# A change to a kernel

A Trainium2 kernel in raw Bass. Each change is traced through the code before it is run; then its result is given, and at the end why.

## The inputs

The reference program's inputs, by name, type and shape:

~~~text
L0_attn_a_x: float32 [2, 1024, 128]
L0_attn_a_Wq: float32 [3, 128, 128]
L0_attn_a_bq: float32 [3, 128]
L0_attn_a_Wk: float32 [3, 128, 128]
L0_attn_a_bk: float32 [3, 128]
L0_attn_a_Wv: float32 [3, 128, 128]
L0_attn_a_bv: float32 [3, 128]
L0_attn_a_Wo: float32 [3, 128, 128]
L0_attn_a_bo: float32 [3, 128]
L0_attn_a_ln_g: float32 [3, 128]
L0_attn_a_ln_b: float32 [3, 128]
L0_attn_a_Wout: float32 [128, 384]
L0_attn_a_bout: float32 [128]
L0_attn_a_ln2_g: float32 [128]
L0_attn_a_ln2_b: float32 [128]
L0_attn_b_Wqkv: float32 [128, 384]
L0_attn_b_Wout: float32 [128, 128]
L0_ffn_Wqkv: float32 [6, 128, 3072]
L0_ffn_q_scale: float32 [6, 64]
L0_ffn_k_scale: float32 [6, 64]
L0_ffn_Wo: float32 [6, 1024, 128]
L0_ffn_ln_g: float32 [6, 128]
L0_ffn_ln_b: float32 [6, 128]
L0_ffn_W1: float32 [6, 128, 682]
L0_ffn_b1: float32 [6, 682]
L0_ffn_W2: float32 [6, 341, 128]
L0_ffn_b2: float32 [6, 128]
~~~

## The kernel

This version passes the check below. Parts that the changes do not touch are left out, as marked.

~~~python
from contextlib import ExitStack
import numpy as np
import concourse.bass as bass
from concourse import mybir
F32 = mybir.dt.float32
BF16 = mybir.dt.bfloat16
ALU = mybir.AluOpType
ACT = mybir.ActivationFunctionType
AX = mybir.AxisListType
P = 128
BATCH, SEQ = 2, 1024
TOK = BATCH * SEQ
HEADS, HD = 16, 8
QT = SEQ // P
QUADS = HEADS // 4
SCALES = 3
DEPTH = 6
TILES = BATCH * QT
LH, LD = 16, 64
INNER = LH * LD
WIN = 32
# ... lines 22 to 26 left out
CH = 512
# ... lines 28 to 73 left out
def build(nc, t, out, scratch):
    with ExitStack() as ctx:
# ... lines 76 to 78 left out
        def sem(name):
            if name not in names:
                names[name] = ctx.enter_context(nc.semaphore(name))
            return names[name]
        ps = ctx.enter_context(nc.psum_tensor("ps", [P, 8, CH], F32))
        res = sb("res", [P, TOK])
        ident = sb("ident", [P, P])
# ... lines 86 to 95 left out
        out_done = sem("out_done")
# ... lines 97 to 195 left out
        at = [0]
# ... lines 197 to 210 left out
        def causal(kind):
# ... lines 212 to 267 left out
            with ExitStack() as local:
                def lb(name, shape, dt=F32):
                    return sb(f"{kind}_{name}", shape, dt, local)
# ... lines 271 to 382 left out
                with nc.Block() as block:
# ... lines 384 to 425 left out
                        def next_weights(u):
                            if not 2 <= u < U:
                                return
                            sp.wait_ge(side_free, order["value", u - 2, 1] + 1)
                            load_unit(sp, u)
# ... lines 431 to 447 left out
                    def _(pe):
# ... lines 449 to 492 left out
                        def values(g, k, part):
                            if not 0 <= g < 4 * U:
                                return
                            G = 4 * u0 + g
# ... lines 497 to 572 left out
                    def _(dve):
# ... lines 574 to 584 left out
                        def gather_maxima(g):
                            if not 0 <= g < 4 * U:
                                return
                            G = 4 * u0 + g
                            dve.wait_ge(s1_free, len(FIRST) * (G + 1))
                            nc.vector.tensor_reduce(nm[:], pm[:, g % 2, :, :], AX.X, ALU.max, negate=True).then_inc(gathered, 1)
                        def beside(what, u, x):
# ... lines 592 to 619 left out
                            elif what == "maxima":
                                G = 4 * u0 + u
# ... lines 622 to 667 left out
                    def _(act):
# ... lines 669 to 678 left out
                        def take_out(g, c):
# ... lines 680 to 682 left out
                            G = 4 * u0 + g
# ... lines 684 to 740 left out
                    def _(pool):
                        def split_maxima(g):
                            G = 4 * u0 + g
# ... lines 744 to 763 left out
                        def quad_values(g):
# ... lines 765 to 767 left out
                            G = 4 * u0 + g
# ... lines 769 to 782 left out
        def layers(call):
            with ExitStack() as local:
                def lb(name, shape, dt=F32):
                    return sb(f"l{call}_{name}", shape, dt, local)
# ... lines 787 to 795 stand in the diff
                gcols = lb("gcols", [P, 3])
                base = lb("base", [P, 4, QT, LD])
                tab = lb("tab", [P, 4, QT, LD])
# ... lines 799 to 810 left out
                mx = lb("mx", [P, LH])
                pe_ = lb("pe", [P, LH, 2 * WIN])
                pn = lb("pn", [P, LH, 2 * WIN])
# ... lines 814 to 821 stand in the diff
                rdev = lb("rdev", [P, 4])
                gl = lb("gl", [P, 3, CH])
                hh = lb("hh", [P, 3, CH])
# ... lines 825 to 847 stand in the diff
                    sp.dma_start(wqk[:, INNER:2 * INNER], t["lWqkv"][bass.ds(L, 1), :, INNER:2 * INNER]).then_inc(IN["wk_in"], 16)
                def load_scales(sp, L):
# ... lines 850 to 857 stand in the diff
                    sp.dma_start(gcols[:, 0:2], t["lgb"][bass.ds(L, 1)]).then_inc(IN["w1_in"], 16)
                def load_w2(sp, L):
                    sp.dma_start(w2[:, 0:2, :], t["lW2"][bass.ds(L, 1), 0:2 * P, :].rearrange("a (g p) o -> p (a g) o", p=P)).then_inc(IN["w2_in"], 16)
                    sp.dma_start(w2[0:85, 2, :], t["lW2"][bass.ds(L, 1), 2 * P:HID, :].rearrange("a p o -> p (a o)")).then_inc(IN["w2_in"], 16)
                    sp.dma_start(gcols[:, 2:3], t["lb2"][bass.ds(L, 1)].rearrange("a (p n) -> p (a n)", n=1)).then_inc(IN["w2_in"], 16)
                def table(pool, a):
                    full = sc[:, a, :].unsqueeze(1).to_broadcast([P, QT, LD])
                    nc.gpsimd.tensor_tensor(tab[:, 2 * a, :, :], base[:, 2 * a, :, :], full, ALU.mult).then_inc(N["tables_done"], 1)
                    for lo, hi in ((0, 32), (32, 0)):
                        part = sc[:, a, hi:hi + 32].unsqueeze(1).to_broadcast([P, QT, 32])
                        nc.gpsimd.tensor_tensor(tab[:, 2 * a + 1, :, lo:lo + 32], base[:, 2 * a + 1, :, lo:lo + 32], part, ALU.mult).then_inc(N["tables_done"], 1)
                with nc.Block() as block:
                    @block.sync
                    def _(sp):
                        sp.dma_start(base[:, :, :, :], t["rot"]).then_inc(lin, 16)
                        sp.dma_start(lmask[:, :, :], t["lmask"]).then_inc(lin, 16)
                        load_scales(sp, 0)
# ... lines 875 to 880 stand in the diff
                    def _(dve):
# ... lines 882 to 887 stand in the diff
                            return
# ... lines 889 to 902 left out
                BEFORE = range(-4, 7)
                TURNS = range(7, 23)
                def tiles_to(final):
                    return TILES if final else 2 * TILES
# ... lines 907 to 909 left out
                def columns(c):
                    return c % 4 // 2, WIN + (c % 2) * CH
# ... lines 912 to 933 stand in the diff
                            done = after(L)
                            tiles = tiles_to(final)
                            def project_qk(t, a):
                                if not 0 <= t < tiles:
                                    return
                                if t % TILES == 0:
# ... lines 940 to 951 stand in the diff
                                                               src[:, x * P:(x + 1) * P], ident[:])
                                last.then_inc(N[what + "_turned"], 1)
                            def scores_may_start(t):
# ... lines 955 to 958 left out
                                pe.wait_ge(*done("k_placed", t + 1))
# ... lines 960 to 971 stand in the diff
                                        scores_may_start(t - 1)
                                    last = nc.tensor.transpose(ps[:, 2 + x // 4, (x % 4) * P:(x % 4 + 1) * P],
                                                               qkn[:, 0, x * P:(x + 1) * P], ident[:])
                                last.then_inc(N["q_turned"], 1)
# ... lines 976 to 981 left out
                            def transpose_p(t):
                                if not 0 <= t < tiles:
# ... lines 984 to 1003 stand in the diff
                                if t + 1 >= tiles:
                                    scores_may_start(t)
                                for h in range(LH):
                                    e = 64 * (h % 2)
                                    for w in range(4):
                                        last = nc.tensor.matmul(
                                            ps[32 * w:32 * w + 32, 4 + h % 2, (h // 2) * 64:(h // 2 + 1) * 64],
                                            qt_[e:e + 64, t % 2, h // 2, 32 * w:32 * w + 32],
# ... lines 1012 to 1075 stand in the diff
                                    return
                                pe.wait_ge(*done("g_read", 2 * c + 2))
                                if c:
                                    pe.wait_ge(*done("h_done", 3 * c))
                                u, o = columns(c)
                                nc.tensor.matmul(ps[:, 7, :], mean_w[:], xb[:, u, o:o + CH], start=True, stop=True).then_inc(N["mean_ready"], 1)
                            def ln_variance(i):
                                c = chunk_at(i, 6, final)
# ... lines 1084 to 1091 stand in the diff
                            def ln_spread(i):
                                c = chunk_at(i, 7, final)
# ... lines 1094 to 1101 left out
                            def gate(i):
                                for g in range(3):
# ... lines 1104 to 1106 left out
                                    if g == 0:
                                        pe.wait_ge(*done("xn_done", c + 1))
# ... lines 1109 to 1116 stand in the diff
                                    c = chunk_at(i, 7 + g, final)
                                    if c is not None:
                                        pe.wait_ge(*done("gelu_done", 3 * c + g + 1))
                                        hidden(c, g, 0, "a_ready")
                            def output(i):
# ... lines 1122 to 1126 left out
                                pe.wait_ge(IN["w2_in"], 48 * (L + first + c // 4 + 1))
                                pe.wait_ge(*done("h_done", 3 * c + 3))
                                for g, (h0, w) in enumerate(HCH):
# ... lines 1130 to 1154 stand in the diff
                            last = nc.tensor.matmul(ps[:, 4 + x, :], identb[:], lmask[:, 0, :].unsqueeze(1).to_broadcast([P, 8, 2 * WIN]), start=True, stop=True)
                        last.then_inc(written, 1)
# ... lines 1157 to 1161 left out
                    def _(act):
                        def program(L, turns, final):
                            done = after(L)
                            tiles = tiles_to(final)
# ... lines 1166 to 1170 left out
                                nc.scalar.activation(sq[:, a, :].rearrange("p (x n) -> p x n", x=2), ps[:, 0:2, :], ACT.Square).then_inc(N["qk"[a] + "_squared"], 1)
                            def place_mask(t):
# ... lines 1173 to 1180 stand in the diff
                                    act.wait_ge(written, call + 1)
                                nc.scalar.activation(ps[:, 4:6, :].rearrange("p e (g j) -> p (e g) j", j=2 * WIN),
                                                     lmask[:, t % QT, :].unsqueeze(1).to_broadcast([P, LH, 2 * WIN]), ACT.Copy).then_inc(N["mask_placed"], 1)
# ... lines 1184 to 1189 left out
                            def place_k(t):
# ... lines 1191 to 1201 left out
                                for x in range(2):
                                    ins = nc.scalar.activation(kt_[:, 4 * x:4 * x + 4, WIN + r * P:WIN + (r + 1) * P],
                                                               ps[:, 2 + x, :].rearrange("p (g n) -> p g n", n=P), ACT.Copy)
                                ins.then_inc(N["k_placed"], 1)
                            def place_p(t):
# ... lines 1207 to 1247 stand in the diff
                                    return
                                act.wait_ge(*done("centred", c + 1))
# ... lines 1250 to 1262 left out
                            def gelu(i):
                                for g in range(3):
# ... lines 1265 to 1269 left out
                                    if c:
# ... lines 1271 to 1294 stand in the diff
                        program(DEPTH - 1, TURNS, True)
                    @block.gpsimd
                    def _(pool):
                        def program(L, turns, final):
                            done = after(L)
                            tiles = tiles_to(final)
                            def turned(t, a):
                                return (turned_k if a else turned_q)[t % 2]
                            def add_rotated(t, a):
                                if not 0 <= t < tiles:
                                    return
                                pool.wait_ge(*done("qk"[a] + "_read", t + 1))
                                nc.gpsimd.tensor_tensor(turned(t, a), turned(t, a), rs[:, a, :], ALU.add).then_inc(N["qk"[a] + "_rotated"], 1)
                            def scale_to_unit(t, a):
                                if not 0 <= t < tiles:
                                    return
                                pool.wait_ge(*done("qk"[a] + "_rotated", t + 1))
                                pool.wait_ge(*done("rn_done", t + 1))
                                pool.wait_ge(*done("qk"[a] + "_turned", t))
                                nc.gpsimd.tensor_tensor(qkn[:, a, :].rearrange("p (h d) -> p h d", d=LD),
                                                        turned(t, a).rearrange("p (h d) -> p h d", d=LD),
                                                        rn[:, a, :].unsqueeze(2).to_broadcast([P, LH, LD]), ALU.mult).then_inc(N["qk"[a] + "_unit"], 1)
                            def normalise(t):
                                if not 0 <= t < tiles:
                                    return
                                pool.wait_ge(*done("rl_done", t + 1))
                                pool.wait_ge(*done("p_turned", t))
                                nc.gpsimd.tensor_tensor(pn[:, :, :], pe_[:, :, :], rl[:].unsqueeze(2).to_broadcast([P, LH, 2 * WIN]), ALU.mult).then_inc(N["p_done"], 1)
                            def next_table(t, a):
                                if t != TILES - 1 or final:
                                    return
                                pool.wait_ge(IN["sc_in"], 32 * (L + first + 2))
                                pool.wait_ge(*done("qk"[a] + "_read", TILES))
                                table(pool, a)
                            for i in turns:
                                add_rotated(i + 3, 1)
                                next_table(i + 3, 1)
                                normalise(i + 1)
                                scale_to_unit(i + 3, 0)
                                scale_to_unit(i + 3, 1)
                                add_rotated(i + 4, 0)
                                next_table(i + 4, 0)
# ... lines 1337 to 1341 left out
                    def _(dve):
                        def program(L, turns, final):
                            done = after(L)
                            tiles = tiles_to(final)
                            def rotate_qk(t, a):
# ... lines 1347 to 1358 left out
                                for lo, hi in ((0, 32), (32, 0)):
                                    ins = nc.vector.tensor_tensor(dsin[:, :, lo:lo + 32], src[:, :, hi:hi + 32],
# ... lines 1361 to 1387 left out
                            def sums(t):
                                if not 0 <= t < tiles:
                                    return
                                dve.wait_ge(*done("exp_done", t + 1))
# ... lines 1392 to 1409 stand in the diff
                                    return
                                dve.wait_ge(*done("g_ready", n + 1))
# ... lines 1412 to 1421 left out
                                nc.vector.tensor_tensor(lnx[:], xb[:, u, o:o + CH], ps[:, 7, :], ALU.subtract).then_inc(N["centred"], 1)
# ... lines 1423 to 1451 left out
                            def stream(i):
# ... lines 1453 to 1456 left out
                                if c == 0:
                                    dve.wait_ge(IN["w2_in"], 48 * (L + first + 1))
                                dve.wait_ge(*done("w2_ready", c + 1))
                                nc.vector.scalar_tensor_tensor(xa[0:64, u, o:o + CH], ps[0:64, 7, :], gcols[0:64, 2:3], xb[0:64, u, o:o + CH], ALU.add, ALU.add)
# ... lines 1461 to 1467 stand in the diff
                                subtract_maxima(i + 1)
                                sum_qk(i + 3, 1)
                                sums(i + 1)
                                rotate_qk(i + 4, 0)
# ... lines 1472 to 1478 stand in the diff
                        program(0, BEFORE, False)
                        with dve.Fori(0, DEPTH - 1) as L:
# ... lines 1481 to 1515 left out
    for i, part in enumerate(parts(slopes)):
# ... lines 1517 to 1519 left out
    half = np.arange(0, LD, 2, dtype=f)
# ... lines 1521 to 1540 left out
def arrays(inputs):
    g = {k.replace("L0_", ""): np.asarray(v) for k, v in inputs.items()}
    def tr(a):
        return np.ascontiguousarray(np.swapaxes(a, -1, -2))
# ... lines 1545 to 1551 stand in the diff
            b1[:, 0:w, half, n] = g["ffn_b1"][:, half * HID + h0:half * HID + h0 + w]
    d = {"x": tr(g["attn_a_x"].reshape(TOK, P)),
         "WqT": tr(g["attn_a_Wq"]), "WkT": tr(g["attn_a_Wk"]), "WvT": tr(g["attn_a_Wv"]), "WoT": tr(g["attn_a_Wo"]),
         "bq": g["attn_a_bq"], "bk": g["attn_a_bk"], "bv": g["attn_a_bv"], "bo": g["attn_a_bo"],
# ... lines 1556 to 1562 stand in the diff
    return {**d, **constants()}
# ... lines 1564 to 1576 left out
~~~

## The check

Each version is built for the chip and then run in the instruction-level simulator with its race detector on. The run must end, and the outputs must be finite and agree with the reference within bounds. A version can fail by a data race, a semaphore race, a deadlock, NaN or inf, wrong values, a read of memory that it has not written, or a refusal by the build. The simulator fills memory that was never written with NaN and refuses most reads of bytes that still belong to an earlier tile.

## Change 1, to the kernel above

~~~diff
--- before.py
+++ after.py
@@ -787,9 +787,8 @@
                 xa = lb("xa", [P, BATCH, XW_COLS])
                 xb = lb("xb", [P, BATCH, XW_COLS])
                 wqk = lb("wqk", [P, 2 * INNER])
-                wvt = lb("wvt", [P, LH // 2, P])
+                wv = lb("wv", [P, INNER])
                 wo = lb("wo", [P, LH // 2, P])
-                mh = lb("mh", [P, LH, P])
                 w1 = lb("w1", [P, 2 * HID])
                 w2 = lb("w2", [P, 3, P])
                 b1 = lb("b1", [P, 2, 3])
@@ -814,8 +813,9 @@
                 rl = lb("rl", [P, LH])
                 lsum = lb("lsum", [P, LH])
                 ptl = lb("ptl", [P, LH // 2, P])
-                xw = lb("xw", [P, 2, 4, P])
-                yb = lb("yb", [P, 2, LH, 2 * P])
+                vrow = lb("vrow", [P, 2, INNER])
+                vw = lb("vw", [P, 2, 4, CH])
+                ot = lb("ot", [P, 2, LH // 2, 2 * P])
                 lnx = lb("lnx", [P, CH])
                 lns = lb("lns", [P, CH])
                 dev = lb("dev", [P, 4])
@@ -825,23 +825,26 @@
                 first = call * DEPTH
                 lin = sem("l_in")
                 written = sem("l_written")
-                IN = {n: sem("l_" + n) for n in ("wq_in", "wk_in", "sc_in", "wv_in", "w1_in", "w2_in")}
+                IN = {n: sem("l_" + n) for n in ("wq_in", "wk_in", "sc_in", "wv_in", "wo_in", "w1_in", "w2_in")}
                 N = {n: sem("l_" + n) for n in (
                     *(what + of for what in "qk" for of in ("_ready", "_squared", "_summed", "_read", "_rotated", "_unit", "_turned", "_placed")),
                     "sd_done", "rmax_done", "rn_done", "mask_placed", "s_ready", "mx_done", "s_read", "exp_done", "sum_done", "rl_done", "p_done", "p_turned", "p_placed",
-                    "xw_ready", "xw_done", "y_ready", "y_read_a", "y_read_v", "g_ready", "g_read", "mh_ready", "mh_read", "tables_done",
+                    "v_ready", "v_placed", "o_ready", "o_read_a", "o_read_v", "g_ready", "g_read", "tables_done",
                     "mean_ready", "centred", "squared", "var_ready", "dev_done", "rstd_done", "diag_done", "spread_ready", "scaled", "xn_done",
                     "gate_ready", "a_ready", "gelu_done", "h_done", "w2_ready", "out_done")}
-                PER = {"y_ready": 2, "y_read_a": 2, "y_read_v": 2}
-                PER_LAYER = {"g_ready": 8, "g_read": 8, "mh_ready": 4, "mh_read": 4, "tables_done": 6,
+                PER_LAYER = {"g_ready": 8, "g_read": 8, "tables_done": 6,
                              **{n: 4 for n in ("mean_ready", "centred", "squared", "var_ready", "dev_done", "rstd_done", "diag_done",
                                                "spread_ready", "scaled", "xn_done", "w2_ready", "out_done")},
                              **{n: 12 for n in ("gate_ready", "a_ready", "gelu_done", "h_done")}}
                 def after(L):
                     def done(name, n):
-                        per = PER_LAYER[name] if name in PER_LAYER else TILES * PER.get(name, 1)
+                        per = PER_LAYER[name] if name in PER_LAYER else TILES
                         return N[name], L * per + first * per + n + START
                     return done
+                v_in = [sem(f"l{call}_v_in{x}") for x in range(2)]
+                MOVES = 10
+                def moved(L, t):
+                    return v_in[t % 2], L * (TILES // 2 * MOVES * 16) + (t // 2 + 1) * MOVES * 16
                 def load_wq(sp, L):
                     sp.dma_start(wqk[:, 0:INNER], t["lWqkv"][bass.ds(L, 1), :, 0:INNER]).then_inc(IN["wq_in"], 16)
                 def load_wk(sp, L):
@@ -850,8 +853,9 @@
                     sp.dma_start(sc[:, 0, :], t["q_scale"][bass.ds(L, 1), :].to_broadcast([P, LD])).then_inc(IN["sc_in"], 16)
                     sp.dma_start(sc[:, 1, :], t["k_scale"][bass.ds(L, 1), :].to_broadcast([P, LD])).then_inc(IN["sc_in"], 16)
                 def load_wv(sp, L):
-                    sp.dma_start(wvt[:, :, :], t["lWvT"][bass.ds(L, 1)]).then_inc(IN["wv_in"], 16)
-                    sp.dma_start(wo[:, :, :], t["lWo"][bass.ds(L, 1)].rearrange("a (g p) o -> p (a g) o", p=P)).then_inc(IN["wv_in"], 16)
+                    sp.dma_start(wv[:], t["lWv"][bass.ds(L, 1)]).then_inc(IN["wv_in"], 16)
+                def load_wo(sp, L):
+                    sp.dma_start(wo[:, :, :], t["lWo"][bass.ds(L, 1)].rearrange("a (g p) o -> p (a g) o", p=P)).then_inc(IN["wo_in"], 16)
                 def load_w1(sp, L):
                     sp.dma_start(w1[:], t["lW1"][bass.ds(L, 1)]).then_inc(IN["w1_in"], 16)
                     sp.dma_start(b1[:, :, :], t["lb1"][bass.ds(L, 1)]).then_inc(IN["w1_in"], 16)
@@ -875,6 +879,7 @@
                         load_wq(sp, 0)
                         load_wk(sp, 0)
                         load_wv(sp, 0)
+                        load_wo(sp, 0)
                         load_w1(sp, 0)
                         load_w2(sp, 0)
                     @block.vector
@@ -882,6 +887,7 @@
                         nc.vector.memset(xa[:, :, :], 0.0)
                         nc.vector.memset(xb[:, :, :], 0.0)
                         nc.vector.memset(kt_[:, :, 0:WIN], 0.0)
+                        nc.vector.memset(vrow[:, 1, :], 0.0)
                     @block.gpsimd
                     def _(pool):
                         if first:
@@ -912,22 +918,52 @@
                 with nc.Block() as block:
                     @block.sync
                     def _(sp):
-                        def next_weights(L):
+                        def program(L, turns, final):
                             done = after(L)
-                            sp.wait_ge(*done("tables_done", 6))
-                            load_scales(sp, L + 1)
-                            sp.wait_ge(*done("mh_ready", 4))
-                            load_wv(sp, L + 1)
-                            sp.wait_ge(*done("q_ready", TILES))
-                            load_wq(sp, L + 1)
-                            sp.wait_ge(*done("k_ready", TILES))
-                            load_wk(sp, L + 1)
-                            sp.wait_ge(*done("h_done", 12))
-                            load_w1(sp, L + 1)
-                            sp.wait_ge(*done("out_done", 4))
-                            load_w2(sp, L + 1)
+                            tiles = tiles_to(final)
+                            def move_values(t):
+                                if not 0 <= t < tiles:
+                                    return
+                                sp.wait_ge(*done("v_placed", t + 1))
+                                if t >= 2:
+                                    sp.wait_ge(*done("o_ready", t - 1))
+                                for e in range(2):
+                                    cols = slice(e * CH, (e + 1) * CH)
+                                    sp.dma_start(vw[64 * e:64 * e + WIN, t % 2, 0, :], vrow[P - WIN:P, (t + 1) % 2, cols]).then_inc(v_in[t % 2], 16)
+                                    sp.dma_start(vw[64 * e + WIN:64 * e + 64, t % 2, 0, :], vrow[0:WIN, t % 2, cols]).then_inc(v_in[t % 2], 16)
+                                    for w in range(1, 4):
+                                        sp.dma_start(vw[64 * e:64 * e + 64, t % 2, w, :], vrow[32 * w - 32:32 * w + 32, t % 2, cols]).then_inc(v_in[t % 2], 16)
+                            def next_weights(i):
+                                if final or turns is BEFORE:
+                                    return
+                                if i == 7:
+                                    sp.wait_ge(*done("tables_done", 6))
+                                    load_scales(sp, L + 1)
+                                elif i == 11:
+                                    sp.wait_ge(*done("q_ready", TILES))
+                                    load_wq(sp, L + 1)
+                                elif i == 12:
+                                    sp.wait_ge(*done("k_ready", TILES))
+                                    load_wk(sp, L + 1)
+                                elif i == 13:
+                                    sp.wait_ge(*done("v_ready", TILES))
+                                    load_wv(sp, L + 1)
+                                elif i == 17:
+                                    sp.wait_ge(*done("g_ready", 8))
+                                    load_wo(sp, L + 1)
+                                elif i == 22:
+                                    sp.wait_ge(*done("h_done", 12))
+                                    load_w1(sp, L + 1)
+                            for i in turns:
+                                next_weights(i)
+                                move_values(i + 2)
+                            if not final and turns is not BEFORE:
+                                sp.wait_ge(*done("out_done", 4))
+                                load_w2(sp, L + 1)
+                        program(0, BEFORE, False)
                         with sp.Fori(0, DEPTH - 1) as L:
-                            next_weights(L)
+                            program(L, TURNS, False)
+                        program(DEPTH - 1, TURNS, True)
                     @block.tensor
                     def _(pe):
                         def program(L, turns, final):
@@ -940,12 +976,30 @@
                                     pe.wait_ge(IN["qk"[a].join(("w", "_in"))], 16 * (L + first + t // TILES + 1))
                                 if t >= TILES and t % 4 == 0 and a == 0:
                                     pe.wait_ge(*done("out_done", (t - TILES) // 4 + 1))
-                                pe.wait_ge(*(done("q_read", t + 1) if a else done("k_read", t)))
+                                if a:
+                                    pe.wait_ge(*done("q_read", t + 1))
+                                elif t >= 2:
+                                    pe.wait_ge(*done("v_placed", t - 1))
+                                else:
+                                    pe.wait_ge(*done("k_read", t))
                                 u, o = t % TILES // QT, WIN + t % QT * P
                                 for x in range(2):
                                     last = nc.tensor.matmul(ps[:, x, :], xa[:, u, o:o + P],
                                                             wqk[:, a * INNER + x * CH:a * INNER + (x + 1) * CH], start=True, stop=True)
                                 last.then_inc(N["qk"[a] + "_ready"], 1)
+                            def project_v(t):
+                                if not 0 <= t < tiles:
+                                    return
+                                if t % TILES == 0:
+                                    pe.wait_ge(IN["wv_in"], 16 * (L + first + t // TILES + 1))
+                                if t + 1 < tiles:
+                                    pe.wait_ge(*done("k_read", t + 2))
+                                else:
+                                    pe.wait_ge(*done("v_placed", t))
+                                u, o = t % TILES // QT, WIN + t % QT * P
+                                for x in range(2):
+                                    last = nc.tensor.matmul(ps[:, x, :], xa[:, u, o:o + P], wv[:, x * CH:(x + 1) * CH], start=True, stop=True)
+                                last.then_inc(N["v_ready"], 1)
                             def turn_over(what, src):
                                 for x in range(8):
                                     last = nc.tensor.transpose(ps[:, 2 + x // 4, (x % 4) * P:(x % 4 + 1) * P],
@@ -960,12 +1014,10 @@
                             def transpose_q(t):
                                 if not 0 <= t < tiles:
                                     return
-                                if t >= 2:
-                                    pe.wait_ge(*done("xw_done", t - 1))
-                                elif t == 1:
+                                if t >= 3:
+                                    pe.wait_ge(*done("p_placed", t - 2))
+                                elif t:
                                     pe.wait_ge(*done("k_placed", t))
-                                if t % TILES in (4, 5) and t - 3 >= 0:
-                                    pe.wait_ge(*done("mh_read", 4 * (t // TILES) + 2 * (t % TILES - 3)))
                                 pe.wait_ge(*done("q_unit", t + 1))
                                 for x in range(8):
                                     if x == 7:
@@ -984,20 +1036,10 @@
                                     return
                                 if t + 2 < tiles:
                                     pe.wait_ge(*done("k_placed", t + 3))
-                                pe.wait_ge(*done("xw_done", t + 1))
+                                else:
+                                    pe.wait_ge(*done("p_placed", t))
                                 pe.wait_ge(*done("p_done", t + 1))
                                 turn_over("p", pn[:, :, :].rearrange("p h j -> p (h j)"))
-                            def value_rows(t):
-                                if not 0 <= t < tiles:
-                                    return
-                                if t:
-                                    pe.wait_ge(*done("p_placed", t))
-                                else:
-                                    pe.wait_ge(*done("k_placed", 2))
-                                for w in range(2):
-                                    o = t % QT * P + 32 * w
-                                    last = nc.tensor.transpose(ps[:, 2, w * P:(w + 1) * P], xa[:, t % TILES // QT, o:o + P], ident[:])
-                                last.then_inc(N["xw_ready"], 1)
                             def score(t):
                                 if not 0 <= t < tiles:
                                     return
@@ -1012,64 +1054,40 @@
                                             kt_[e:e + 64, h // 2, t % KRING * P + 32 * w:t % KRING * P + 32 * w + 64],
                                             start=False, stop=True, skip_group_check=True)
                                 last.then_inc(N["s_ready"], 1)
-                            def mix(t, half):
-                                if not 0 <= t < tiles:
-                                    return
-                                if half == 0:
-                                    pe.wait_ge(*done("xw_done", t + 1))
-                                    pe.wait_ge(*done("p_placed", t + 1))
-                                    if t + 1 < tiles:
-                                        pe.wait_ge(*done("s_read", t + 2))
-                                pe.wait_ge(*done("y_read_v", 2 * t + half))
-                                pe.wait_ge(*done("y_read_a", 2 * t + half))
-                                for w in range(2):
-                                    for e in range(2):
-                                        ww = 2 * half + w
-                                        rows = slice(64 * e, 64 * e + 64)
-                                        last = nc.tensor.matmul(ps[:, 4 + e, w * 256:(w + 1) * 256], xw[rows, t % 2, ww, :],
-                                                                ptl[rows, :, 32 * ww:32 * ww + 32], start=w == 0, stop=True, skip_group_check=True)
-                                last.then_inc(N["y_ready"], 1)
-                            def project(i, part):
+                            def weigh(t):
+                                if not 0 <= t < tiles:
+                                    return
+                                pe.wait_ge(*moved(L, t))
+                                pe.wait_ge(*done("p_placed", t + 1))
+                                if t + 1 < tiles:
+                                    pe.wait_ge(*done("s_read", t + 2))
+                                else:
+                                    pe.wait_ge(*done("o_read_a", t))
+                                    pe.wait_ge(*done("o_read_v", t))
+                                for g in range(0, LH // 2, 2):
+                                    for w in range(4):
+                                        for x in range(4):
+                                            e, at = x % 2, g + x // 2
+                                            c = e if x < 2 else 1 - e
+                                            last = nc.tensor.matmul(ps[64 * c:64 * c + 64, 4 + at // 4, at % 4 * P + 32 * w:at % 4 * P + 32 * w + 32],
+                                                                    vw[64 * e:64 * e + 64, t % 2, w, at * LD:(at + 1) * LD],
+                                                                    ptl[64 * e:64 * e + 64, at, 32 * w:32 * w + 32], start=True, stop=True)
+                                last.then_inc(N["o_ready"], 1)
+                            def project(i):
                                 n, half = divmod(i - 2, 2)
                                 if not 0 <= n < tiles // 2:
                                     return
-                                if part == 0:
-                                    pe.wait_ge(*done("mh_read", 4 * (n // 8) + 2 * half + 2))
-                                    if half == 0:
-                                        pe.wait_ge(*done("y_read_v", 4 * n + 4))
-                                        pe.wait_ge(*done("y_read_a", 4 * n + 4))
-                                        pe.wait_ge(*done("g_read", n))
-                                for h in range(8 * half + 4 * part, 8 * half + 4 * part + 4):
-                                    last = nc.tensor.matmul(ps[:, 6, 0:2 * P], mh[:, h, :], yb[:, n % 2, h, :], start=h == 0, stop=h == LH - 1,
+                                if half == 0:
+                                    if n % 8 == 0:
+                                        pe.wait_ge(IN["wo_in"], 16 * (L + first + n // 8 + 1))
+                                    pe.wait_ge(*done("o_read_v", 2 * n + 2))
+                                    pe.wait_ge(*done("o_read_a", 2 * n + 2))
+                                    pe.wait_ge(*done("g_read", n))
+                                for g in range(4 * half, 4 * half + 4):
+                                    last = nc.tensor.matmul(ps[:, 6, 0:2 * P], wo[:, g, :], ot[:, n % 2, g, :], start=g == 0, stop=g == LH // 2 - 1,
                                                             skip_group_check=True)
-                                if half == 1 and part == 1:
+                                if half == 1:
                                     last.then_inc(N["g_ready"], 1)
-                            def head_weights(g, e, bank):
-                                for x in range(4):
-                                    h = 8 * g + 2 * x + e
-                                    last = nc.tensor.matmul(ps[:, bank, x * P:(x + 1) * P], wvt[64 * e:64 * e + 64, h // 2, :],
-                                                            wo[64 * e:64 * e + 64, h // 2, :], start=True, stop=True)
-                                last.then_inc(N["mh_ready"], 1)
-                            def head_weights_at(i, g, e):
-                                turn = i % TILES
-                                if turn - 1 != g or (final and i >= TILES):
-                                    return
-                                layer = i // TILES
-                                if e == 0:
-                                    if g == 0:
-                                        pe.wait_ge(IN["wv_in"], 32 * (L + first + layer + 1))
-                                        if layer:
-                                            pe.wait_ge(*done("h_done", 8))
-                                        head_weights(g, e, 7)
-                                    else:
-                                        pe.wait_ge(*done("mh_read", 4 * layer + 2))
-                                        if layer:
-                                            pe.wait_ge(*done("centred", 4))
-                                        head_weights(g, e, 7)
-                                else:
-                                    if i >= 0:
-                                        pe.wait_ge(*done("p_placed", i + 1))
-                                    head_weights(g, e, 3)
                             def ln_mean(i):
                                 c = chunk_at(i, 6, final)
                                 if c is None:
@@ -1084,8 +1102,6 @@
                                 if c is None:
                                     return
                                 pe.wait_ge(*done("squared", c + 1))
-                                if i % TILES == 2 and not (final and i >= TILES):
-                                    pe.wait_ge(*done("mh_read", 4 * (i // TILES) + 3))
                                 for x in range(4):
                                     last = nc.tensor.matmul(ps[:, 7, x:x + 1], lns[:, x * P:(x + 1) * P], mean_w[:, 0:1], start=True, stop=True)
                                 last.then_inc(N["var_ready"], 1)
@@ -1109,8 +1125,6 @@
                                         pe.wait_ge(IN["w1_in"], 48 * (L + first + c // 4 + 1))
                                     else:
                                         pe.wait_ge(*done("h_done", 3 * c + g))
-                                    if i % TILES == 1 and not (final and i >= TILES):
-                                        pe.wait_ge(*done("mh_read", 4 * (i // TILES) + 1))
                                     hidden(c, g, 1, "gate_ready")
                             def other(i):
                                 for g in range(3):
@@ -1130,25 +1144,19 @@
                                     last = nc.tensor.matmul(ps[:, 7, :], w2[0:w, g, :], hh[0:w, g, :], start=g == 0, stop=g == 2)
                                 last.then_inc(N["w2_ready"], 1)
                             for i in turns:
-                                mix(i - 1, 1)
                                 project_qk(i + 3, 1)
                                 ln_mean(i)
                                 ln_spread(i)
-                                head_weights_at(i, 0, 0)
                                 transpose_q(i + 2)
                                 score(i + 1)
                                 transpose_k(i + 2)
+                                project_v(i + 2)
                                 gate(i)
-                                head_weights_at(i, 1, 0)
+                                transpose_p(i)
                                 project_qk(i + 4, 0)
-                                transpose_p(i)
-                                project(i, 0)
+                                project(i)
                                 ln_variance(i)
-                                head_weights_at(i, 0, 1)
-                                head_weights_at(i, 1, 1)
-                                project(i, 1)
-                                mix(i, 0)
-                                value_rows(i + 1)
+                                weigh(i)
                                 other(i)
                                 output(i)
                         for x in range(2):
@@ -1173,8 +1181,8 @@
                                 if not 0 <= t < tiles:
                                     return
                                 if t >= 2:
-                                    act.wait_ge(*done("y_read_a", 2 * t - 2))
-                                    act.wait_ge(*done("y_read_v", 2 * t - 2))
+                                    act.wait_ge(*done("o_read_a", t - 1))
+                                    act.wait_ge(*done("o_read_v", t - 1))
                                 elif t:
                                     act.wait_ge(*done("s_read", t))
                                 else:
@@ -1207,41 +1215,28 @@
                                 if not 0 <= t < tiles:
                                     return
                                 act.wait_ge(*done("p_turned", t + 1))
-                                act.wait_ge(*done("y_ready", 2 * t))
+                                act.wait_ge(*done("o_ready", t))
                                 nc.scalar.activation(ptl[:, :, :].rearrange("p (x g) n -> p x (g n)", x=2), ps[:, 2:4, :], ACT.Copy).then_inc(N["p_placed"], 1)
-                            def place_value_rows(t):
-                                if not 0 <= t < tiles:
-                                    return
-                                act.wait_ge(*done("xw_ready", t + 1))
-                                if t >= 2:
-                                    act.wait_ge(*done("y_ready", 2 * t - 2))
-                                turned = ps[:, 2, 0:2 * P].rearrange("p (w n) -> p w n", n=P)
-                                for r, e in ((0, 0), (1, 1), (0, 1), (1, 0)):
-                                    ins = nc.scalar.activation(xw[64 * e:64 * e + 64, t % 2, 2 * r:2 * r + 2, :], turned[64 * r:64 * r + 64], ACT.Copy)
-                                ins.then_inc(N["xw_done"], 1)
+                            def place_v(t):
+                                if not 0 <= t < tiles:
+                                    return
+                                act.wait_ge(*done("v_ready", t + 1))
+                                if t:
+                                    act.wait_ge(*moved(L, t - 1))
+                                nc.scalar.activation(vrow[:, t % 2, :].rearrange("p (x n) -> p x n", x=2), ps[:, 0:2, :], ACT.Copy).then_inc(N["v_placed"], 1)
                             def exponentials(t):
                                 if not 0 <= t < tiles:
                                     return
                                 act.wait_ge(*done("s_read", t + 1))
                                 nc.scalar.activation(pe_[:, :, :], pe_[:, :, :], ACT.Exp, scale=8.0).then_inc(N["exp_done"], 1)
-                            def take_mixed(t, half):
-                                if not 0 <= t < tiles:
-                                    return
-                                act.wait_ge(*done("y_ready", 2 * t + half + 1))
+                            def take_weighed(t):
+                                if not 0 <= t < tiles:
+                                    return
+                                act.wait_ge(*done("o_ready", t + 1))
                                 if t >= 4:
                                     act.wait_ge(*done("g_ready", t // 2 - 1))
-                                o = t % 2 * P + half * 64
-                                for w in range(2):
-                                    ins = nc.scalar.activation(
-                                        yb[:, t // 2 % 2, :, o + 32 * w:o + 32 * w + 32].rearrange("p (g e) n -> p e g n", e=2)[:, 0],
-                                        ps[:, 4, w * 256:(w + 1) * 256].rearrange("p (g n) -> p g n", n=WIN), ACT.Copy)
-                                ins.then_inc(N["y_read_a"], 1)
-                            def take_head_weights(i, g, e):
-                                if i % TILES - 1 != g or (final and i >= TILES):
-                                    return
-                                act.wait_ge(*done("mh_ready", 4 * (i // TILES) + 2 * g + e + 1))
-                                nc.scalar.activation(mh[:, 8 * g:8 * g + 8, :].rearrange("p (r e) n -> p e r n", e=2)[:, e],
-                                                     ps[:, 3 if e else 7, :].rearrange("p (r n) -> p r n", n=P), ACT.Copy).then_inc(N["mh_read"], 1)
+                                o = t % 2 * P
+                                nc.scalar.activation(ot[:, t // 2 % 2, 0:4, o:o + P], ps[:, 4, :].rearrange("p (g n) -> p g n", n=P), ACT.Copy).then_inc(N["o_read_a"], 1)
                             def ln_square(i):
                                 c = chunk_at(i, 6, final)
                                 if c is None:
@@ -1271,24 +1266,19 @@
                                         act.wait_ge(*done("h_done", 3 * c + g - 2))
                                     nc.scalar.activation(gl[0:w, g, :], ps[0:w, 7, :], ACT.Gelu, bias=b1[0:w, 1, g:g + 1]).then_inc(N["gelu_done"], 1)
                             for i in turns:
-                                take_mixed(i - 1, 1)
+                                take_weighed(i - 1)
                                 place_mask(i + 1)
                                 square_qk(i + 3, 1)
                                 place_q(i + 2)
-                                take_head_weights(i, 0, 0)
                                 ln_square(i)
                                 place_k(i + 2)
-                                take_head_weights(i, 1, 0)
+                                place_v(i + 2)
                                 exponentials(i + 1)
+                                place_p(i)
                                 square_qk(i + 4, 0)
-                                place_p(i)
                                 deviations(i + 3)
                                 ln_deviation(i)
                                 gelu(i)
-                                take_head_weights(i, 0, 1)
-                                take_head_weights(i, 1, 1)
-                                take_mixed(i, 0)
-                                place_value_rows(i + 1)
                         program(0, BEFORE, False)
                         with act.Fori(0, DEPTH - 1) as L:
                             program(L, TURNS, False)
@@ -1392,18 +1382,14 @@
                                 nc.vector.tensor_reduce(lsum[:], pe_[:, :, :], AX.X, ALU.add).then_inc(N["sum_done"], 1)
                                 dve.wait_ge(*done("sum_done", t + 1))
                                 nc.vector.reciprocal(rl[:], lsum[:]).then_inc(N["rl_done"], 1)
-                            def take_mixed(t, half):
-                                if not 0 <= t < tiles:
-                                    return
-                                dve.wait_ge(*done("y_ready", 2 * t + half + 1))
+                            def take_weighed(t):
+                                if not 0 <= t < tiles:
+                                    return
+                                dve.wait_ge(*done("o_ready", t + 1))
                                 if t >= 4:
                                     dve.wait_ge(*done("g_ready", t // 2 - 1))
-                                o = t % 2 * P + half * 64
-                                for w in range(2):
-                                    ins = nc.vector.tensor_copy(
-                                        yb[:, t // 2 % 2, :, o + 32 * w:o + 32 * w + 32].rearrange("p (g e) n -> p e g n", e=2)[:, 1],
-                                        ps[:, 5, w * 256:(w + 1) * 256].rearrange("p (g n) -> p g n", n=WIN))
-                                ins.then_inc(N["y_read_v"], 1)
+                                o = t % 2 * P
+                                nc.vector.tensor_copy(ot[:, t // 2 % 2, 4:8, o:o + P], ps[:, 5, :].rearrange("p (g n) -> p g n", n=P)).then_inc(N["o_read_v"], 1)
                             def take_projected(i):
                                 n, half = divmod(i - 2, 2)
                                 if half == 0 or not 0 <= n < tiles // 2:
@@ -1461,7 +1447,7 @@
                                 nc.vector.scalar_tensor_tensor(xa[64:P, u, o + 1:o + 1 + CH], ps[64:P, 7, :], gcols[64:P, 2:3],
                                                                xb[64:P, u, o + 1:o + 1 + CH], ALU.add, ALU.add).then_inc(N["out_done"], 1)
                             for i in turns:
-                                take_mixed(i - 1, 1)
+                                take_weighed(i - 1)
                                 ln_centre(i)
                                 ln_scale(i)
                                 rotate_qk(i + 3, 1)
@@ -1472,7 +1458,6 @@
                                 reciprocal_norms(i + 3)
                                 ln_factors(i)
                                 take_projected(i)
-                                take_mixed(i, 0)
                                 sum_qk(i + 4, 0)
                                 product(i)
                                 stream(i)
@@ -1545,7 +1530,10 @@
     def wrap(a):
         return np.concatenate([a, a[:1]])
     wv = g["ffn_Wqkv"][:, :, 2 * INNER:]
-    wvt = np.ascontiguousarray(wv.reshape(DEPTH, P, LH // 2, P).transpose(0, 3, 2, 1))
+    wv = np.ascontiguousarray(wv.reshape(DEPTH, P, LH // 2, 2, LD).transpose(0, 1, 3, 2, 4)).reshape(DEPTH, P, INNER)
+    wo = g["ffn_Wo"].reshape(DEPTH, LH // 2, 2, LD, P).copy()
+    wo[:, 1::2] = wo[:, 1::2, ::-1]
+    wo = wo.reshape(DEPTH, INNER, P)
     b1 = np.zeros((DEPTH, P, 2, 3), np.float32)
     for half in range(2):
         for n, (h0, w) in enumerate(HCH):
@@ -1556,7 +1544,7 @@
          "ln_g": g["attn_a_ln_g"], "ln_b": g["attn_a_ln_b"], "WoutT": tr(g["attn_a_Wout"]),
          "bout": g["attn_a_bout"], "ln2_g": g["attn_a_ln2_g"], "ln2_b": g["attn_a_ln2_b"],
          "bWqkv": g["attn_b_Wqkv"], "bWout": g["attn_b_Wout"],
-         "lWqkv": wrap(g["ffn_Wqkv"]), "lWvT": wrap(wvt), "lWo": wrap(g["ffn_Wo"]),
+         "lWqkv": wrap(g["ffn_Wqkv"]), "lWv": wrap(wv), "lWo": wrap(wo),
          "q_scale": wrap(g["ffn_q_scale"]), "k_scale": wrap(g["ffn_k_scale"]),
          "lgb": np.stack([g["ffn_ln_g"], g["ffn_ln_b"]], axis=-1), "lb2": g["ffn_b2"], "lW1": g["ffn_W1"], "lb1": b1,
          "lW2": g["ffn_W2"]}
~~~

### Trace

1. Hunks in order.
   - Tiles: `wvt`, `mh`, `xw`, `yb` go. `wv`, `vrow`, `vw`, `ot` come.
   - Semaphores: `wo_in`, `v_ready`, `v_placed`, `o_ready`, `o_read_a`, `o_read_v` and `v_in[0..1]` come. The `xw`, `y` and `mh` names go, and so does `PER`.
   - Loads: `load_wv` and `load_wo` are separate. `vrow[:, 1, :]` is zeroed.
   - Sync: a per-turn program with `move_values` (10 DMAs per tile) and spread-out `next_weights`.
   - Tensor: `project_v` (banks 0, 1) and `weigh` (banks 4, 5). `project` uses `wo` and `ot` (bank 6). `mix`, `value_rows` and `head_weights` go. Waits of `project_qk`, `transpose_q` and `transpose_p` change.
   - Scalar and Vector: `place_v` and `take_weighed`. `place_mask` waits on `o_read_*`.
   - Host: the columns of `wv` and the rows of `wo` are permuted.

2. Space. Removed per partition: 4096 + 8192 + 4096 + 32768 = 49152 bytes. Added: 4096 + 8192 + 16384 + 16384 = 45056. The total shrinks.

3. Do the counts of `v_in` agree? `move_values(t)` issues 2 × (1+1+3) = 10 DMAs of 16, so 160 per tile on `v_in[t % 2]`. One layer has 8 tiles per parity, 1280, which is `TILES // 2 * MOVES * 16`. Tile 0 gives 160 and tile 15 gives 1280. Tile 24 seen from layer L gives 1280L + 2080, the same as tile 8 of L+1. The semaphores carry `call` in their name, so no `first` or `START` is needed. Can tiles t and t+2 mix on one semaphore? The later move waits `done("o_ready", t - 1)`, which for tile t+2 is `weigh(t)`, and that has waited `moved(L, t)`. The full count is always met first. Closed.

4. Is `vrow` overwritten while a DMA reads it? `place_v(t)` writes slot t % 2, read by moves t-2 and t-1. It waits `moved(L, t - 1)`, and `place_v(t-1)` on the same queue waited `moved(L, t - 2)`. Tile 0's look-back reads rows 96 to 127 of `vrow[:, 1]`, zeroed in the first block. `place_v(1)` waits for move 0. Slot `vw[t % 2]` is freed by `o_ready` t-1, that is `weigh(t-2)`. Closed.

5. Can the sync queue stall the others? At i=11 it waits for 16 `q_ready`. Tile 15 is projected in PE turn 11, which needs `v_placed` 14, and `place_v(13)` needs `moved` 12, issued at sync turn 10. At i=12, `k_ready` 16 is produced early in PE turn 12, after `weigh(11)`, whose move was issued at turn 9. At i=13, `v_ready` 16 needs `k_read` 17, which needs the weights loaded at turn 12, and `place_v(14)` needs move 13 from turn 11. At i=17, `g_ready` 8 comes from `project(17)` (n=7, half=1). Before it PE needs `v_placed` 20, and `place_v(19)` needs move 18 from turn 16. No cycle in these lines.

6. Banks 0 and 1. `project_v(t)` waits `k_read` t+2, the readers of k for tile t+1. `project_qk(t, 0)` waits `v_placed` t-1, that is `place_v(t-2)`, issued earlier in the same turn. Banks 2 and 3: `transpose_q(t)` waits `p_placed` t-2, that is `place_p(t-3)`, the last user. For t = 1, 2 no p has been turned, and `k_placed` t covers it. Both close.

7. Layout. `wv` columns are ordered (e, g, d), so `vw[64e + j, ., w, 64g + d]` holds head 2g+e. `ptl[64e + j, g, q]` holds the same head. In `weigh`, odd `at` puts head parity e at c = 1-e, and the host swaps the two halves of `wo` for odd g on a copied array. The product with `wo[:, g, :]` is right.

8. Now the written bits in banks 4 and 5. Who relies on them? `score` issues `start=False` matmuls onto what `place_mask` wrote by ScalarE. The Trainium skill's PSUM page says that ScalarE writes do not change the bits, that a matmul without the first flag adds where the bit is set and overwrites where it is clear, and that a first-flag matmul clears the whole bank over the quadrants it writes. The mask survives only if all bits of banks 4 and 5 are set. They are set at the beginning by `ps[:, 4 + x, :]` with `start=True` over all 512 columns.

9. How did the removed `mix` leave them? `start=w == 0` on columns 0:256 cleared the bank and set those, then w=1 with `start=False` hit clear bits, overwrote 256:512 and set them. All 512 bits were set again. That code passes, and its w=1 half would add onto old scores if the simulator did not clear the whole bank, so the clearing is modelled.

10. What does `weigh` leave? Every matmul has `start=True` and writes 32 columns on 64 partitions. For bank 4 the last pass is g=2, w=3: x=0 writes partitions 0:64, columns 352:384. x=1 writes 64:128, same columns. x=2 (at=3, c=1) writes 64:128, columns 480:512. x=3 (c=0) writes 0:64, columns 480:512. Each clears the bank in its two quadrants. At the end only 480:512 is marked on all partitions. Bank 5 ends alike with g=6. The data of the other columns stay, so `take_weighed` reads right values.

11. Follow the turns. Turn -1: `score(0)`. Turn 0: `score(1)`, then `weigh(0)`. Both scores meet full bits and are right. Turn 1: `place_mask(2)` waits `o_read_*` 1 and writes the mask over all 1024 columns. `score(2)` then runs with `start=False` at columns `(h // 2) * 64`. For h=0, columns 0:64 have clear bits, so the product replaces the mask. Only the upper half of heads 14 and 15 (480:512) still adds. Within `score(2)` each region is written once per w, so nothing restores the mask.

12. Effect: from tile 2 of the first layer on, keys that the mask should remove (the look-back of a batch's first window at tile 8, later keys in a window) enter maxima, exponentials and sums. They come from written, finite keys, so no NaN follows. With six layers and almost every tile affected, the difference is far from rounding. Every schedule gives it.

13. Row tiles. x=1 reads rows 64:128 and x=2 rows 0:64, and both write bank 4, partitions 64:128, with no wait between them. The skill's PSUM page says two TensorE writes from different row tiles of one tiling mode into one bank and quadrant raise a collision on the chip. The old `mix` kept one row tile per bank (`4 + e`). Whether the race detector follows overlap inside one engine's queue is not shown. A report there would come at `weigh(0)`, before the values are compared.

14. Ranking. The lost mask is certain, because the bits follow from the printed flags and the simulator follows them. The row-tile collision is a real hazard on silicon and a possible race report. Waits, counts, space and layout closed. The forecast is finite output that misses the reference, with a bank conflict as the alternative.

Verdict before the run: it gives wrong values (chance of passing: 5 in 100).

### Result

The version failed with a data race.

~~~text
PsumBankConflict: PSUM bank conflict (core 0): PE WRITE(ps) and the earlier PE WRITE(ps) both use PSUM bank 4, partitions 64-95, and nothing orders them: the earlier instruction is PE instruction #6860 and engine PE is only synchronized with PE instructions through #6856. PSUM collision: two Tensor Engine matmuls from different row tiles (stationary operands at SBUF partitions 64 and 0, tiling mode 64x64) write the same PSUM bank quadrant (partitions 64-127 and 64-127) without ordering. The PE array runs different row tiles of one tiling mode concurrently; on trn2 this is NRT error 1004 (PSUM_COLLISION) at 4 or more fp32 columns per matmul and silently wrong sums at 1-2 columns.
Prior Instruction I-15953 :  PE Matmult out=[dt.float32@ps_set+264192:[[4096, 64], [1, 32]]] in=[dt.float32@l0_ptl_set+65536:[[1024, 64], [1, 32]], dt.float32@l0_vw_set+262144:[[4096, 64], [1, 64]]] start_tensor_calc=True stop_tensor_calc=True tile_size=(64, 64) tile_position=(64, 64) 
Current Instruction I-15954 :  PE Matmult out=[dt.float32@ps_set+264320:[[4096, 64], [1, 32]]] in=[dt.float32@l0_ptl_set+128:[[1024, 64], [1, 32]], dt.float32@l0_vw_set+64:[[4096, 64], [1, 64]]] start_tensor_calc=True stop_tensor_calc=True tile_size=(64, 64) tile_position=(0, 64) 
~~~

## Trying a fix

Step 13 names it: I-15953 (rows 64, x=1) and I-15954 (rows 0, x=2) both write bank 4, partitions 64-127, in `weigh`. Each row tile needs its own bank, with `wo` reordered to match. Steps 8 to 11 name the lost bits; one clearing `start` per bank and column half restores them.

~~~diff
--- before.py
+++ after.py
@@ -1068,9 +1068,10 @@
                                     for w in range(4):
                                         for x in range(4):
-                                            e, at = x % 2, g + x // 2
-                                            c = e if x < 2 else 1 - e
-                                            last = nc.tensor.matmul(ps[64 * c:64 * c + 64, 4 + at // 4, at % 4 * P + 32 * w:at % 4 * P + 32 * w + 32],
+                                            e, c = x % 2, x // 2
+                                            at = g + c
+                                            last = nc.tensor.matmul(ps[64 * c:64 * c + 64, 4 + e, at // 2 * P + 32 * w:at // 2 * P + 32 * w + 32],
                                                                     vw[64 * e:64 * e + 64, t % 2, w, at * LD:(at + 1) * LD],
-                                                                    ptl[64 * e:64 * e + 64, at, 32 * w:32 * w + 32], start=True, stop=True)
+                                                                    ptl[64 * e:64 * e + 64, at, 32 * w:32 * w + 32],
+                                                                    start=g == 0 and w == 0, stop=True, skip_group_check=True)
                                 last.then_inc(N["o_ready"], 1)
                             def project(i):
@@ -1532,6 +1533,5 @@
     wv = g["ffn_Wqkv"][:, :, 2 * INNER:]
     wv = np.ascontiguousarray(wv.reshape(DEPTH, P, LH // 2, 2, LD).transpose(0, 1, 3, 2, 4)).reshape(DEPTH, P, INNER)
-    wo = g["ffn_Wo"].reshape(DEPTH, LH // 2, 2, LD, P).copy()
-    wo[:, 1::2] = wo[:, 1::2, ::-1]
+    wo = g["ffn_Wo"].reshape(DEPTH, LH // 4, 2, 2, LD, P).transpose(0, 3, 1, 2, 4, 5)
     wo = wo.reshape(DEPTH, INNER, P)
     b1 = np.zeros((DEPTH, P, 2, 3), np.float32)
~~~

Row tile e now writes only bank 4 + e, as `score` does. In each bank and column half one matmul clears the bits and the other fifteen overwrite and set the rest, so all 512 columns are marked for the next mask. Block 4e + k holds heads 4k + e and 4k + 2 + e, which the new order of `wo` matches. Waits and space stay. The risk is a fault in the new sync program or in left-out lines that this one hid. Chance of passing: 85 in 100.

The patched version passed the check.

The run confirms that the row placement, the reordered `wo` and the single clearing `start` pass together, although the patched version was not run on a chip. It does not prove the bank change or the flag change alone. The patch cures the collision and adds no wait. It gives up the pairing in which x=0 and x=1 write opposite partition halves.

## Why change 1 failed

The rule is in the Trainium skill's PSUM page: different row tiles of one tiling mode may not write one bank and quadrant at the same time, and software must order them. TensorE queue order does not prevent it, and disjoint columns do not help. Before the change, `mix` kept each row slice in its own bank with `4 + e`. A chip would meet the same fault: at 32 fp32 columns per matmul the skill gives error 1004.

The trace in hindsight. Step 13 found the exact pair, x=1 and x=2 in bank 4, but hedged with "Whether the race detector follows overlap inside one engine's queue is not shown", and step 14 ranked it below the lost mask. Yet the check lists a race detector, and the skill's rule makes this pair of one engine's writes a collision. Step 13 itself placed the report at `weigh(0)`, before any output comparison, so step 14 forecast a value fault although a possible report stood ahead of it. The deliberate `4 + e` of the removed `mix` pointed the same way.

The lost mask of steps 8 to 12 stands by the skill's rule on written bits, but its effect was not run. The patched version lacks it: `start=g == 0 and w == 0` clears each bank half once, and the 16 pieces of 32 columns then set all 512.

To carry over. When matmuls from different row tiles are rearranged, list row tile, bank and output partitions for each matmul, and compare every pair that no wait separates, not only neighbours: writes from two different row tiles of one tiling mode into one bank and quadrant need an order between them, even in disjoint columns. Rank a collision at the first such pair ahead of a value fault seen only in the output.
